# Edge-filter loop: the second of each step's four filter columns moves from VectorE to ScalarE, with its bias added by TensorE

A Trainium2 kernel in raw Bass, reviewed for correctness before it was run.

## The reference

~~~python
import numpy as np
import jax
import jax.numpy as jnp
def _softmax(x, axis=-1):
    return jax.nn.softmax(x, axis=axis)
def _gelu(x):
    return jax.nn.gelu(x, approximate=True)
def _silu(x):
    return jax.nn.silu(x)
def _sigmoid(x):
    return jax.nn.sigmoid(x)
def _layernorm(x, axis=-1, eps=1e-05):
    m = jnp.mean(x, axis=axis, keepdims=True)
    v = jnp.var(x, axis=axis, keepdims=True)
    return (x - m) / jnp.sqrt(v + eps)
def _scatter_add(tgt, idx, src, axis=0):
    return tgt.at[idx].add(src)
def _segment_sum(src, seg, n):
    return jax.ops.segment_sum(src, seg, n)
kernel_name = 'mk_gps_d1_gnn_r8_44b1e4'
def setup_inputs(seed: int=0):
    np.random.seed(seed)
    _w = jnp.asarray
    def _rec_inputs():
        import jax
        import jax.numpy as jnp
        _gk = jax.random.key(seed)
        x = -0.0006008 + 1.001 * jax.random.normal(jax.random.fold_in(_gk, 1), (1250, 512), jnp.float32)
        src = jax.random.randint(jax.random.fold_in(_gk, 2), (40000,), 0, 1250, jnp.int32)
        dst = jax.random.randint(jax.random.fold_in(_gk, 3), (40000,), 0, 1250, jnp.int32)
        _o = jnp.argsort(dst, stable=True)
        src = src[_o]
        dst = dst[_o]
        edge_attr_20 = jax.random.uniform(jax.random.fold_in(_gk, 12), (40000, 20), jnp.float32, 0.0, 0.999999)
        edge_attr_3 = -0.0005747 + 0.998114 * jax.random.normal(jax.random.fold_in(_gk, 13), (40000, 3), jnp.float32)
        edge_weight = jax.random.uniform(jax.random.fold_in(_gk, 14), (40000,), jnp.float32, 0.0, 0.999973)
        return (x, src, dst, edge_attr_20, edge_attr_3, edge_weight)
    x, src, dst, edge_attr_20, edge_attr_3, edge_weight = _rec_inputs()
    def _L0_gnn_setup():
        import jax, jax.numpy as jnp
        import numpy as np
        N_ATOMS = 625
        N_EDGES = 6250
        C = 128
        F = 128
        N_RBF = 20
        LOG2 = float(np.log(2.0))
        Y0 = float(1.0 / np.sqrt(4.0 * np.pi))
        Y1_SCALE = float(np.sqrt(3.0 / (4.0 * np.pi)))
        def shifted_softplus(x):
            return jax.nn.softplus(x) - LOG2
        def _forward(x, idx_i, idx_j, f_ij, rcut_ij, r_ij, W_in2f_s, W_in2f_v, Wf1, bf1, Wf2, bf2, W1_s, W1_v, W2_s, W2_v):
            n = x.shape[0]
            e = r_ij.shape[0]
            xs = x[:, :C] @ (W_in2f_s / np.sqrt(C))
            xv = jnp.einsum('nci,cf->nfi', x[:, C:].reshape(n, C, 3), W_in2f_v) / np.sqrt(C)
            sj = xs[idx_j]
            vj = xv[idx_j]
            u = r_ij / jnp.linalg.norm(r_ij, axis=-1, keepdims=True)
            Yv = Y1_SCALE * u
            o0a = sj * Y0
            o0b = jnp.einsum('efi,ei->ef', vj, Yv) / np.sqrt(3.0)
            s2 = jnp.stack([o0a, o0b], axis=-1).reshape(e, 2 * F)
            ova = sj[:, :, None] * Yv[:, None, :]
            ovb = vj * Y0
            v2 = jnp.stack([ova, ovb], axis=2)
            w1 = jnp.cross(vj, Yv[:, None, :]) / np.sqrt(2.0)
            ax, ay, az = (vj[..., 0], vj[..., 1], vj[..., 2])
            bx, by, bz = (Yv[:, None, 0], Yv[:, None, 1], Yv[:, None, 2])
            t = jnp.stack([(ax * by + ay * bx) / np.sqrt(2.0), (ay * bz + az * by) / np.sqrt(2.0), (2.0 * az * bz - ax * bx - ay * by) / np.sqrt(6.0), (az * bx + ax * bz) / np.sqrt(2.0), (ax * bx - ay * by) / np.sqrt(2.0)], axis=-1)
            h = shifted_softplus(f_ij @ Wf1 + bf1)
            W = (h @ Wf2 + bf2) * rcut_ij[:, None]
            m_s = s2 * W[:, :2 * F]
            m_v = (v2.reshape(e, 2 * F, 3) * W[:, 2 * F:4 * F, None]).reshape(e, 6 * F)
            m_w = (w1 * W[:, 4 * F:5 * F, None]).reshape(e, 3 * F)
            m_t = (t * W[:, 5 * F:6 * F, None]).reshape(e, 5 * F)
            x_ij = jnp.concatenate([m_s, m_v, m_w, m_t], axis=1)
            agg = jax.ops.segment_sum(x_ij, idx_i, num_segments=n)
            S = agg[:, :2 * F] @ (W1_s / np.sqrt(2 * F))
            V = jnp.einsum('nmi,mc->nci', agg[:, 2 * F:8 * F].reshape(n, 2 * F, 3), W1_v) / np.sqrt(2 * F)
            S = shifted_softplus(S)
            S = S @ (W2_s / np.sqrt(C))
            V = jnp.einsum('nci,cd->ndi', V, W2_v) / np.sqrt(C)
            return jnp.concatenate([S, V.reshape(n, 3 * C)], axis=1)
        key = jax.random.key(seed)
        ks = jax.random.split(key, 16)
        f32 = jnp.float32
        x = jax.random.normal(ks[0], (N_ATOMS, 4 * C), f32)
        idx_i = jnp.sort(jax.random.randint(ks[1], (N_EDGES,), 0, N_ATOMS))
        idx_j = jax.random.randint(ks[2], (N_EDGES,), 0, N_ATOMS)
        f_ij = jax.random.uniform(ks[3], (N_EDGES, N_RBF), f32)
        rcut_ij = jax.random.uniform(ks[4], (N_EDGES,), f32)
        r_ij = jax.random.normal(ks[5], (N_EDGES, 3), f32)
        W_in2f_s = jax.random.normal(ks[6], (C, F), f32)
        W_in2f_v = jax.random.normal(ks[7], (C, F), f32)
        Wf1 = jax.random.normal(ks[8], (N_RBF, F), f32) / np.sqrt(N_RBF)
        bf1 = 0.1 * jax.random.normal(ks[9], (F,), f32)
        Wf2 = jax.random.normal(ks[10], (F, 6 * F), f32) / np.sqrt(F)
        bf2 = 0.1 * jax.random.normal(ks[11], (6 * F,), f32)
        W1_s = jax.random.normal(ks[12], (2 * F, C), f32)
        W1_v = jax.random.normal(ks[13], (2 * F, C), f32)
        W2_s = jax.random.normal(ks[14], (C, C), f32)
        W2_v = jax.random.normal(ks[15], (C, C), f32)
        return dict(x=x, idx_i=idx_i, idx_j=idx_j, f_ij=f_ij, rcut_ij=rcut_ij, r_ij=r_ij, W_in2f_s=W_in2f_s, W_in2f_v=W_in2f_v, Wf1=Wf1, bf1=bf1, Wf2=Wf2, bf2=bf2, W1_s=W1_s, W1_v=W1_v, W2_s=W2_s, W2_v=W2_v)
    _L0_gnn_all = _L0_gnn_setup()
    _L0_gnn_in = {k: v for k, v in _L0_gnn_all.items() if k in ('W_in2f_s', 'W_in2f_v', 'Wf1', 'bf1', 'Wf2', 'bf2', 'W1_s', 'W1_v', 'W2_s', 'W2_v')}
    del _L0_gnn_all
    def _L0_mix_setup():
        import jax, jax.numpy as jnp
        import numpy as np
        HEADS = 8
        DIM_HEAD = 64
        key = jax.random.key(seed)
        ks = jax.random.split(key, 6)
        dim = 512
        inner = HEADS * DIM_HEAD
        x = jax.random.normal(ks[0], (4, 512, dim), dtype=jnp.float32)
        s = 1.0 / np.sqrt(dim)
        Wq = jax.random.normal(ks[1], (dim, inner), dtype=jnp.float32) * s
        Wk = jax.random.normal(ks[2], (dim, inner), dtype=jnp.float32) * s
        Wv = jax.random.normal(ks[3], (dim, inner), dtype=jnp.float32) * s
        Wo = jax.random.normal(ks[4], (inner, dim), dtype=jnp.float32) * (1.0 / np.sqrt(inner))
        bo = jax.random.normal(ks[5], (dim,), dtype=jnp.float32) * 0.01
        return {'x': x, 'Wq': Wq, 'Wk': Wk, 'Wv': Wv, 'Wo': Wo, 'bo': bo}
    _L0_mix_all = _L0_mix_setup()
    _L0_mix_in = {k: v for k, v in _L0_mix_all.items() if k in ('Wq', 'Wk', 'Wv', 'Wo', 'bo')}
    del _L0_mix_all
    def _L0_ffn_setup():
        import jax, jax.numpy as jnp
        import numpy as np
        B, C, IN_LEN, OUT_LEN, E, TOP_K, N_I = (1, 1024, 512, 512, 8, 2, 16)
        key = jax.random.key(seed)
        ks = jax.random.split(key, 8)
        w = lambda k, shape, sc=0.02: jax.random.normal(k, shape, dtype=jnp.float32) * sc
        return {'x': jax.random.normal(ks[0], (B, C, IN_LEN), dtype=jnp.float32), 'Ins_tk': jax.random.normal(ks[1], (B, N_I, OUT_LEN), dtype=jnp.float32), 'gate_w': w(ks[2], (IN_LEN, E)), 'expert_w': w(ks[3], (E, IN_LEN, OUT_LEN)), 'expert_b': jnp.zeros((E, OUT_LEN), dtype=jnp.float32), 'gamma_w': w(ks[4], (E, OUT_LEN)), 'beta_w': w(ks[5], (E, OUT_LEN, OUT_LEN)), 'rmod_w': w(ks[6], (OUT_LEN, E))}
    _L0_ffn_all = _L0_ffn_setup()
    _L0_ffn_in = {k: v for k, v in _L0_ffn_all.items() if k in ('Ins_tk', 'gate_w', 'expert_w', 'expert_b', 'gamma_w', 'beta_w', 'rmod_w')}
    del _L0_ffn_all
    return {'x': x, 'src': src, 'dst': dst, 'edge_attr_20': edge_attr_20, 'edge_attr_3': edge_attr_3, 'edge_weight': edge_weight, 'L0_gnn_W_in2f_s': _L0_gnn_in['W_in2f_s'], 'L0_gnn_W_in2f_v': _L0_gnn_in['W_in2f_v'], 'L0_gnn_Wf1': _L0_gnn_in['Wf1'], 'L0_gnn_bf1': _L0_gnn_in['bf1'], 'L0_gnn_Wf2': _L0_gnn_in['Wf2'], 'L0_gnn_bf2': _L0_gnn_in['bf2'], 'L0_gnn_W1_s': _L0_gnn_in['W1_s'], 'L0_gnn_W1_v': _L0_gnn_in['W1_v'], 'L0_gnn_W2_s': _L0_gnn_in['W2_s'], 'L0_gnn_W2_v': _L0_gnn_in['W2_v'], 'L0_mix_Wq': _L0_mix_in['Wq'], 'L0_mix_Wk': _L0_mix_in['Wk'], 'L0_mix_Wv': _L0_mix_in['Wv'], 'L0_mix_Wo': _L0_mix_in['Wo'], 'L0_mix_bo': _L0_mix_in['bo'], 'L0_ffn_Ins_tk': _L0_ffn_in['Ins_tk'], 'L0_ffn_gate_w': _L0_ffn_in['gate_w'], 'L0_ffn_expert_w': _L0_ffn_in['expert_w'], 'L0_ffn_expert_b': _L0_ffn_in['expert_b'], 'L0_ffn_gamma_w': _L0_ffn_in['gamma_w'], 'L0_ffn_beta_w': _L0_ffn_in['beta_w'], 'L0_ffn_rmod_w': _L0_ffn_in['rmod_w']}
def reference(x, src, dst, edge_attr_20, edge_attr_3, edge_weight, L0_gnn_W_in2f_s, L0_gnn_W_in2f_v, L0_gnn_Wf1, L0_gnn_bf1, L0_gnn_Wf2, L0_gnn_bf2, L0_gnn_W1_s, L0_gnn_W1_v, L0_gnn_W2_s, L0_gnn_W2_v, L0_mix_Wq, L0_mix_Wk, L0_mix_Wv, L0_mix_Wo, L0_mix_bo, L0_ffn_Ins_tk, L0_ffn_gate_w, L0_ffn_expert_w, L0_ffn_expert_b, L0_ffn_gamma_w, L0_ffn_beta_w, L0_ffn_rmod_w):
    import jax
    import jax.numpy as jnp
    def _L0_gnn_ref(x, idx_i, idx_j, f_ij, rcut_ij, r_ij, W_in2f_s, W_in2f_v, Wf1, bf1, Wf2, bf2, W1_s, W1_v, W2_s, W2_v):
        import jax, jax.numpy as jnp
        import numpy as np
        N_ATOMS = 625
        N_EDGES = 6250
        C = 128
        F = 128
        N_RBF = 20
        LOG2 = float(np.log(2.0))
        Y0 = float(1.0 / np.sqrt(4.0 * np.pi))
        Y1_SCALE = float(np.sqrt(3.0 / (4.0 * np.pi)))
        def shifted_softplus(x):
            return jax.nn.softplus(x) - LOG2
        def _forward(x, idx_i, idx_j, f_ij, rcut_ij, r_ij, W_in2f_s, W_in2f_v, Wf1, bf1, Wf2, bf2, W1_s, W1_v, W2_s, W2_v):
            n = x.shape[0]
            e = r_ij.shape[0]
            xs = x[:, :C] @ (W_in2f_s / np.sqrt(C))
            xv = jnp.einsum('nci,cf->nfi', x[:, C:].reshape(n, C, 3), W_in2f_v) / np.sqrt(C)
            sj = xs[idx_j]
            vj = xv[idx_j]
            u = r_ij / jnp.linalg.norm(r_ij, axis=-1, keepdims=True)
            Yv = Y1_SCALE * u
            o0a = sj * Y0
            o0b = jnp.einsum('efi,ei->ef', vj, Yv) / np.sqrt(3.0)
            s2 = jnp.stack([o0a, o0b], axis=-1).reshape(e, 2 * F)
            ova = sj[:, :, None] * Yv[:, None, :]
            ovb = vj * Y0
            v2 = jnp.stack([ova, ovb], axis=2)
            w1 = jnp.cross(vj, Yv[:, None, :]) / np.sqrt(2.0)
            ax, ay, az = (vj[..., 0], vj[..., 1], vj[..., 2])
            bx, by, bz = (Yv[:, None, 0], Yv[:, None, 1], Yv[:, None, 2])
            t = jnp.stack([(ax * by + ay * bx) / np.sqrt(2.0), (ay * bz + az * by) / np.sqrt(2.0), (2.0 * az * bz - ax * bx - ay * by) / np.sqrt(6.0), (az * bx + ax * bz) / np.sqrt(2.0), (ax * bx - ay * by) / np.sqrt(2.0)], axis=-1)
            h = shifted_softplus(f_ij @ Wf1 + bf1)
            W = (h @ Wf2 + bf2) * rcut_ij[:, None]
            m_s = s2 * W[:, :2 * F]
            m_v = (v2.reshape(e, 2 * F, 3) * W[:, 2 * F:4 * F, None]).reshape(e, 6 * F)
            m_w = (w1 * W[:, 4 * F:5 * F, None]).reshape(e, 3 * F)
            m_t = (t * W[:, 5 * F:6 * F, None]).reshape(e, 5 * F)
            x_ij = jnp.concatenate([m_s, m_v, m_w, m_t], axis=1)
            agg = jax.ops.segment_sum(x_ij, idx_i, num_segments=n)
            S = agg[:, :2 * F] @ (W1_s / np.sqrt(2 * F))
            V = jnp.einsum('nmi,mc->nci', agg[:, 2 * F:8 * F].reshape(n, 2 * F, 3), W1_v) / np.sqrt(2 * F)
            S = shifted_softplus(S)
            S = S @ (W2_s / np.sqrt(C))
            V = jnp.einsum('nci,cd->ndi', V, W2_v) / np.sqrt(C)
            return jnp.concatenate([S, V.reshape(n, 3 * C)], axis=1)
        return _forward(x, idx_i, idx_j, f_ij, rcut_ij, r_ij, W_in2f_s, W_in2f_v, Wf1, bf1, Wf2, bf2, W1_s, W1_v, W2_s, W2_v)
    def _L0_mix_ref(x, Wq, Wk, Wv, Wo, bo):
        import jax, jax.numpy as jnp
        import numpy as np
        HEADS = 8
        DIM_HEAD = 64
        b, n, _ = x.shape
        h, d = (HEADS, DIM_HEAD)
        q = (x @ Wq).reshape(b, n, h, d).transpose(0, 2, 1, 3)
        k = (x @ Wk).reshape(b, n, h, d).transpose(0, 2, 1, 3)
        v = (x @ Wv).reshape(b, n, h, d).transpose(0, 2, 1, 3)
        q = jax.nn.softmax(q, axis=-1)
        k = jax.nn.softmax(k, axis=-1)
        context = jnp.einsum('bhnd,bhne->bhde', k, v)
        out = jnp.einsum('bhnd,bhde->bhne', q, context)
        out = out.transpose(0, 2, 1, 3).reshape(b, n, h * d)
        return out @ Wo + bo
    def _L0_ffn_ref(x, Ins_tk, gate_w, expert_w, expert_b, gamma_w, beta_w, rmod_w):
        import jax, jax.numpy as jnp
        import numpy as np
        B, C, IN_LEN, OUT_LEN, E, TOP_K, N_I = (1, 1024, 512, 512, 8, 2, 16)
        Bx, Cx, L = x.shape
        xf = x.reshape(-1, L)
        ins = Ins_tk[0]
        router_gamma = jnp.mean(ins @ rmod_w, axis=0)
        logits = xf @ gate_w + router_gamma
        probs = jax.nn.softmax(logits.astype(jnp.float32), axis=-1)
        rw, sel = jax.lax.top_k(probs, TOP_K)
        combine = jnp.sum(jax.nn.one_hot(sel, E, dtype=rw.dtype) * rw[..., None], axis=1)
        gam = jnp.mean(ins @ gamma_w.T, axis=0)
        bet = jnp.einsum('nh,ehd->ed', ins, beta_w) / N_I
        eo = jnp.einsum('nl,eld->end', xf, expert_w) + expert_b[:, None, :]
        mod = gam[:, None, None] * eo + bet[:, None, :]
        out = jnp.einsum('ne,end->nd', combine, mod)
        return out.reshape(Bx, Cx, OUT_LEN)
    xn = _layernorm(x, axis=-1)
    x = x + _L0_gnn_ref(xn, src, dst, edge_attr_20, edge_weight, edge_attr_3, L0_gnn_W_in2f_s, L0_gnn_W_in2f_v, L0_gnn_Wf1, L0_gnn_bf1, L0_gnn_Wf2, L0_gnn_bf2, L0_gnn_W1_s, L0_gnn_W1_v, L0_gnn_W2_s, L0_gnn_W2_v) + _L0_mix_ref(xn[None], L0_mix_Wq, L0_mix_Wk, L0_mix_Wv, L0_mix_Wo, L0_mix_bo)[0]
    x = x + _L0_ffn_ref(_layernorm(x, axis=-1)[None], L0_ffn_Ins_tk, L0_ffn_gate_w, L0_ffn_expert_w, L0_ffn_expert_b, L0_ffn_gamma_w, L0_ffn_beta_w, L0_ffn_rmod_w)[0]
    return x
_drawn_inputs = setup_inputs
def setup_inputs(seed=0):
    import zlib
    import numpy as np
    out = dict(_drawn_inputs(seed))
    spreads = {'L0_ffn_expert_b': (0.0, 0.8)}
    factors = {'L0_mix_bo': 6.336,
     'L0_ffn_expert_w': 3.934,
     'L0_ffn_gamma_w': 5.064,
     'L0_ffn_rmod_w': 4.401}
    for name, (base, spread) in spreads.items():
        noise = np.random.default_rng([zlib.crc32(name.encode()), seed]).standard_normal(out[name].shape)
        drawn = base * np.exp(spread * noise) if base else spread * noise
        out[name] = jnp.asarray(drawn.astype(out[name].dtype))
    for name, factor in factors.items():
        out[name] = (out[name] * factor).astype(out[name].dtype)
    return out
~~~

## The kernel before

This version passed the check below.

Parts that the change does not touch are left out, as marked.

~~~python
from contextlib import ExitStack
import numpy as np
import concourse.bass as bass
from concourse import mybir
F32 = mybir.dt.float32
F32R = mybir.dt.float32r
BF16 = mybir.dt.bfloat16
I32 = mybir.dt.int32
ALU = mybir.AluOpType
ACT = mybir.ActivationFunctionType
AX_X = mybir.AxisListType.X
ds = bass.ds
P = 128
GROUP = 512
TPQ = GROUP // P
QPI = 4
STEP = 4
RING = 4
EPS = 1e-5
def upto(i, per, j):
    return i * per + (j + 1)
def whole(i, s, n):
    return i * (QPI * n) + (s + 1) * n
def real(count):
    return not isinstance(count, int) or count >= 1
def gps_layer(nc, x, src, dst, edge_attr_20, edge_attr_3, edge_weight, W_in2f_s, W_in2f_v, Wf1, bf1, Wf2, bf2,
              W1_s, W1_v, W2_s, W2_v, Wq, Wk, Wv, Wo, bo, Ins_tk, gate_w, expert_w, expert_b, gamma_w, beta_w,
              rmod_w, out):
    N, D = x.shape
    E, R = edge_attr_20.shape
    C = W_in2f_s.shape[0]
    KD = D // P
    NB = 10
    NT = N // NB
    HEADS, DH = 8, 64
    X8, OUT = expert_w.shape[0], expert_w.shape[2]
    NI = Ins_tk.shape[1]
    GROUPS = (E + NB * (GROUP - 1)) // GROUP
    GROUPS = -(-GROUPS // QPI) * QPI
    NCOL = GROUPS * TPQ
    FULL = E // P
    REM = E - FULL * P
    RC1 = FULL + 1
    SPARE = NCOL - FULL
    REC = 4 * C + 8
    COLS = RING * STEP
    STEPS = -(-RC1 // STEP)
    LOOPED = STEPS * STEP
    MSG = 8 * C
    Y0 = float(1.0 / np.sqrt(4.0 * np.pi))
    assert NB * NT == N and NT <= P and C == P and RC1 <= LOOPED <= NCOL and REM % 32 == 0 and OUT == D
    rec_dram = nc.dram_tensor("edge_records", [NCOL * P, REC], F32, kind="Internal").ap()
    tab_dram = nc.dram_tensor("node_table", [N, 4 * C], F32, kind="Internal").ap()
    ctx = ExitStack()
    with ctx:
        def sb(name, shape, dt=F32):
            return ctx.enter_context(nc.sbuf_tensor(name, shape, dt))
        def sem(name):
            return ctx.enter_context(nc.semaphore(name))
        def sems(name, n):
            return [sem(f"{name}{k}") for k in range(n)]
        PS = ctx.enter_context(nc.psum_tensor("PS", [P, 8, 512], F32))
        X = sb("X", [P, NB, D])
# ... lines 64 to 99 left out
        WE_SLOTS = 3
# ... lines 101 to 103 left out
        RR = sb("RR", [P, r2_words + r1_words])
# ... lines 105 to 128 left out
        hT = r2(2 * 512).rearrange("p (h n) -> p h n", h=2)
        Fst = r2(2 * STEP * P).rearrange("p (h c r) -> p h c r", h=2, r=P)
        b2_rows = r2(4 * C)
        we = R2[:, 0:WE_SLOTS * KD * OUT].rearrange("p (e k n) -> p e k n", e=WE_SLOTS, k=KD)
# ... lines 133 to 146 left out
        KN = c1(NB * D).rearrange("p (t n) -> p t n", t=NB)
        VN = c1(NB * D).rearrange("p (t n) -> p t n", t=NB)
        QT = c1(KD * NB * NT).rearrange("p (t k n) -> p t k n", t=NB, k=KD)
        wo = c1(KD * D).rearrange("p (k n) -> p k n", k=KD)
        c1_late = c1.at
        XN = c1(2 * D).rearrange("p (s n) -> p s n", s=2)
        XT = c1(2 * KD * NT).rearrange("p (s k n) -> p s k n", s=2, k=KD)
        TAB = c1(2 * D).rearrange("p (s n) -> p s n", s=2)
        QW = c1(D)
        wsv = c1(2 * C).rearrange("p (w n) -> p w n", w=2)
        MO = wqkv[:, 0, :, :]
# ... lines 158 to 160 left out
        ZW, ZPAD = 96, 104
# ... lines 162 to 172 left out
        acc = R1[:, acc_at:r1_words]
        wf2_high = rounded("wf2_high", (2 * KD + 1) * D, [P, 4, C])
        wf2_low = rounded("wf2_low", (2 * KD + 2) * D, [P, 4, C])
        c2 = Carve((2 * KD + 3) * D)
        ST = c2(COLS * REC).rearrange("p (s r) -> p s r", r=REC)
        idxst = c2(COLS).bitcast(I32)
        h_high = rounded("h_high", c2.at, [P, 2, 512])
        h_low = rounded("h_low", c2.at + 1024, [P, 2, 512])
        c2(2048)
        wf1_high = rounded("wf1_high", c2.at, [P, P])
# ... lines 183 to 185 left out
        RBS, GBS, MBS, OHS, PSS = 6, 5, 2, 3, 4
        GROWS, MROWS = 5, 7
# ... lines 188 to 192 left out
        GB = below(GBS * TPQ * GROWS * C).rearrange("p (s t k n) -> p s t k n", s=GBS, t=TPQ, k=GROWS)
        RB = below(RBS * TPQ * REC).rearrange("p (s t r) -> p s t r", s=RBS, t=TPQ)
        OH = below(OHS * TPQ * P).rearrange("p (s t n) -> p s t n", s=OHS, t=TPQ)
        MB = below(MBS * TPQ * MROWS * C).rearrange("p (s t k n) -> p s t k n", s=MBS, t=TPQ, k=MROWS)
        c4 = Carve()
        AT = c4(2 * 8 * P).rearrange("p (s k n) -> p s k n", s=2, k=8)
        S1 = c4(2 * 4 * P).rearrange("p (s k n) -> p s k n", s=2, k=4)
        sz = c4(2 * P).rearrange("p (s n) -> p s n", s=2)
        XF = c4(2 * D).rearrange("p (s n) -> p s n", s=2)
# ... lines 202 to 268 left out
        wf2_h, wf2_l = sem("wf2_high_ready"), sem("wf2_low_ready")
        w_psum, w_act, w_dve = sem("filter_psum"), sem("filter_by_act"), sem("filter_by_dve")
        b2_psum, b2_ready = sem("b2_psum"), sem("b2_rows_ready")
        scattered = sems("step_scattered", RING)
        indirect_turn = sem("indirect_turn")
        rec_in = sems("record_in", RBS)
# ... lines 275 to 289 left out
        xf_even, xf_odd, xfT_psum = sem("xf_even_ready"), sem("xf_odd_ready"), sem("xfT_psum")
        xT_h, xT_l = sem("xT_high_ready"), sem("xT_low_ready")
        logitT_psum, logitT_ready = sem("logitT_psum"), sem("logitT_ready")
        logit_psum, shift_ready, prob_exp = sem("logit_psum"), sem("logits_shifted"), sem("logits_exp")
        comb_ready, combT_psum, combT_ready, bias_psum = (sem("combine_ready"), sem("combineT_psum"),
                                                          sem("combineT_ready"), sem("expert_bias_psum"))
        eo_psum, eo_used = sem("expert_psum"), sem("expert_used")
        bias_added = sem("expert_bias_added")
        o_out = sem("output_stored")
        block = ctx.enter_context(nc.Block())
        row_parts = (slice(0, NT // 16 * 16), slice(NT // 16 * 16, NT))
        quads = [(t, min(4, NB - t)) for t in range(0, NB, 4)]
        XF_SPREAD = NB - 3
        def xf_bank(t):
            return 7 if t < XF_SPREAD else (0, 1, 7)[t - XF_SPREAD]
        MO_STEP = 1
        MI_STEP = MO_STEP + KD
        GAM_STEP = MI_STEP + 1
        Y_STEP = GAM_STEP + 1
        BETA_STEP = Y_STEP + KD * NB
        BETA_PER = 2
        BB_STEP = BETA_STEP + X8 * KD // BETA_PER
        ZERO_STEP = BB_STEP + 1
        GOFF_STEP = GAM_STEP + 3
        ZERO_PARTS = 10
        assert ZERO_STEP + ZERO_PARTS <= STEPS
        def landed(c):
            return 16 * STEP * len(range(c, STEPS, RING))
        def exists(i, c):
            return not isinstance(i, int) or RING * i + c < STEPS
        def columns_of(i, c):
            first = (i * RING + c) * STEP
            return slice(first, first + STEP) if isinstance(i, int) else ds(first, STEP)
        @block.sync
        def _(sp):
            xv = x.rearrange("(t p) d -> p t d", p=NT)
            for ts, s in zip((slice(0, 2), slice(2, NB)), x_in):
                for rows in row_parts:
                    sp.dma_start(X[rows, ts, :], xv[rows, ts, :]).then_inc(s, 16)
            sp.dma_start(wsv[:, 0, :], W_in2f_s).then_inc(wsv_in, 16)
            sp.dma_start(wsv[:, 1, :], W_in2f_v).then_inc(wsv_in, 16)
            for w, (wt, s) in enumerate(zip((Wq, Wk, Wv), wqkv_in)):
                if w == 1:
                    sp.wait_ge(edge_in, 16 * 6)
                sp.dma_start(wqkv[:, w, 0, :], wt[0:C, :]).then_inc(s, 16)
                sp.dma_start(wqkv[:, w, 1:KD, :], wt[C:D, :].rearrange("(c i) n -> c i n", i=3)).then_inc(s, 16)
            sp.dma_start(wo, Wo.rearrange("(k p) n -> p k n", p=P)).then_inc(wo_in, 16)
            sp.dma_start(w1s[:, :, :], W1_s.rearrange("(f a) c -> f a c", a=2)).then_inc(w12_in, 16)
            sp.dma_start(w1v[:, :, :], W1_v.rearrange("(f a) c -> f a c", a=2)).then_inc(w12_in, 16)
            sp.dma_start(w2s[:, :], W2_s).then_inc(w12_in, 16)
            sp.dma_start(w2v[:, :], W2_v).then_inc(w12_in, 16)
            sp.dma_start(gate[:, :, :], gate_w.rearrange("(k p) e -> p k e", p=P)).then_inc(w12_in, 16)
            for t in range(NB):
# ... lines 343 to 353 left out
            for e in range(X8):
                if e >= 4:
                    sp.wait_ge(beta_used, e - 3)
                sp.dma_start(bslot[e % 4], beta_w[e].rearrange("(k p) n -> p k n", p=P)).then_inc(beta_in[e % 4], 16)
            for c in range(RING):
                sp.wait_ge(scattered[c], landed(c))
            sp.wait_ge(empty_scattered, 16 * (NCOL - LOOPED))
# ... lines 361 to 388 left out
        def _(pool):
            steps = [0]
            def step(ins):
                steps[0] += 1
                ins.then_inc(pool_step, 1)
                pool.wait_ge(pool_step, steps[0])
            g = nc.gpsimd
            g.memset(srci[:, :], 0)
            g.memset(dsti[:, :], 0)
            g.memset(rraw[:, :, :], 1.0).then_inc(edge_zero, 1)
            pool.wait_ge(edge_zero, 1)
            g.dma_start(rraw[:, 0:FULL, :], edge_attr_3[0:P * FULL, :].rearrange("(p c) i -> p c i", p=P))\
                .then_inc(edge_in, 16)
# ... lines 402 to 423 left out
            g.iota(goff[:, :], pattern=[[1, GROUPS]], base=0, channel_multiplier=0).then_inc(consts, 1)
            pool.wait_ge(edge_zero, 2)
            g.dma_start(rcut[:, 0:FULL], edge_weight[0:P * FULL].rearrange("(p c) -> p c", p=P)).then_inc(rcut_in, 16)
            g.dma_start(rcut[0:REM, FULL:RC1], edge_weight.rearrange("(n o) -> n o", o=1)[P * FULL:E, :])\
                .then_inc(rcut_in, 16)
            g.dma_start(wf2raw, Wf2[:, 0:4 * C]).then_inc(wf_in, 16)
            g.dma_start(b2raw, bf2.rearrange("(o n) -> o n", o=1)[:, 0:4 * C].to_broadcast([3, 4 * C]))\
                .then_inc(b2_in, 16)
            g.dma_start(wf1[0:R, :], Wf1).then_inc(wf_in, 16)
            g.dma_start(wf1[R:R + 1, :], bf1.rearrange("(o n) -> o n", o=1)).then_inc(wf_in, 16)
            g.dma_start(wf1[32:32 + R, :], Wf1).then_inc(wf_in, 16)
            pool.wait_ge(b2_parts, 1)
            for k in range(3):
                g.dma_start(b2s[k:k + 1, :, :].rearrange("p k n -> p (k n)"), b2p[k][k:k + 1, :])\
                    .then_inc(b2_placed, 16)
            pool.wait_ge(v_psum, 1)
            g.dma_start(Fe[:, 0:FULL, :], edge_attr_20[0:P * FULL, :].rearrange("(p c) r -> p c r", p=P))\
                .then_inc(f_in, 16)
            g.dma_start(Fe[0:REM, FULL, :], edge_attr_20[P * FULL:E, :]).then_inc(f_in, 16)
            pool.wait_ge(places_ready, 1)
            g.memset(empty, 0.0).then_inc(empty_ready, 1)
            pool.wait_ge(empty_ready, 1)
            for c in range(LOOPED, NCOL):
                g.indirect_dma_start(out=rec_dram, out_offset=bass.IndirectOffsetOnAxis(ap=posi[:, c:c + 1], axis=0),
                                     in_=empty, in_offset=None).then_inc(empty_scattered, 16)
            def scatter(i, c):
                for j in range(c * STEP, (c + 1) * STEP):
                    if j % STEP == 0:
                        pool.wait_ge(w_act, upto(i, RING, c))
                    else:
                        pool.wait_ge(w_dve, upto(i, RING * (STEP - 1), c * (STEP - 1) + j % STEP - 1))
                    pool.wait_ge(staged, upto(i, RING, c))
                    pool.sem_inc(indirect_turn, 1)
                    place = bass.IndirectOffsetOnAxis(ap=idxst[:, j:j + 1], axis=0)
                    g.indirect_dma_start(out=rec_dram, out_offset=place,
                                         in_=ST[:, j, :], in_offset=None).then_inc(scattered[c], 16)
            for m in range(STEPS):
                scatter(m // RING, m % RING)
            for q in range(GROUPS):
                pool.wait_ge(rec_in[q % RBS], 16 * (q // RBS + 1))
                if q >= GBS:
                    pool.wait_ge(pc_ready, (q - GBS + 1) * TPQ)
                    pool.wait_ge(summed, (q - GBS + 1) * TPQ)
                pool.sem_inc(indirect_turn, 1)
                for t in range(TPQ):
                    idx = RB[:, q % RBS, t, 4 * C + 4:4 * C + 5].bitcast(I32)
                    g.indirect_dma_start(out=GB[:, q % GBS, t, 1:5, :].rearrange("p k n -> p (k n)"), out_offset=None,
                                         in_=tab_dram, in_offset=bass.IndirectOffsetOnAxis(ap=idx, axis=0))\
                        .then_inc(gathered[q % GBS], 16)
            for t in range(NB):
                r, w = rstd[0:NT, t:t + 1], newton[0:NT, t:t + 1]
                pool.wait_ge(std2_ready, t + 1)
                step(g.tensor_tensor(w, r, r, ALU.mult))
                step(g.tensor_tensor(w, w, var_eps[0:NT, t:t + 1], ALU.mult))
                step(g.tensor_scalar(w, w, -0.5, 1.5, ALU.mult, ALU.add))
                g.tensor_tensor(r, r, w, ALU.mult).then_inc(rstd2_ready, 1)
                if t % 2 == 0:
                    pool.wait_ge(rstd2_ready, t + 1)
                    if t >= 2:
                        pool.wait_ge(xfT_psum, t - 1)
                    g.tensor_scalar(XF[0:NT, 0, :], X[0:NT, t, :], aggr[0:NT, t, 0:1], r, ALU.subtract, ALU.mult)\
                        .then_inc(xf_even, 1)
        @block.scalar
        def _(act):
            a = nc.scalar
            def std_of(ts, part):
                act.wait_ge(var_ready, part + 1)
                a.activation(rstd[0:NT, ts], var_eps[0:NT, ts], ACT.Sqrt).then_inc(std_ready, 1)
            def evac_xT(t):
                act.wait_ge(xT_psum, t + 1)
                if t >= 2:
                    act.wait_ge(v_psum, t - 1)
                a.activation(XT[:, t % 2, :, :].rearrange("p k n -> p (k n)"), PS[:, t % 2, 0:KD * NT], ACT.Copy)\
                    .then_inc(xT_ready, 1)
            std_of(slice(0, 2), 0)
# ... lines 499 to 503 left out
            for t in range(NB):
# ... lines 505 to 507 left out
                if t >= 2:
                    act.wait_ge(tab_out[t % 2], 32 * (t // 2))
                a.activation(TAB[0:NT, t % 2, :], PS[0:NT, 2, :], ACT.Copy, scale=Y0 / float(np.sqrt(C)))\
                    .then_inc(tab_ready, 1)
                act.wait_ge(q_shift, t + 1)
# ... lines 513 to 515 left out
                act.wait_ge(v_psum, t + 1)
                a.activation(VN[0:NT, t, :], PS[0:NT, 5, :], ACT.Copy).then_inc(v_ready, 1)
                act.wait_ge(qT_psum, t + 1)
                a.activation(QT[:, t, :, :].rearrange("p k n -> p (k n)"), PS[:, 6, 0:KD * NT], ACT.Copy)\
                    .then_inc(qT_ready, 1)
            act.wait_ge(ctx_psum, 1)
            act.wait_ge(ctx_zero, 1)
            for hh in range(2):
                r = slice(hh * DH, (hh + 1) * DH)
                a.activation(ctxT[r, :, hh * DH:(hh + 1) * DH],
                             PS[r, 7, :].rearrange("p (k n) -> p k n", k=KD)[:, :, hh * DH:(hh + 1) * DH], ACT.Copy)\
                    .then_inc(ctx_ready, 1)
            act.wait_ge(wf_in, 64)
            a.activation(wf1_high[:, :], wf1[:, :], ACT.Copy).then_inc(wf2_h, 1)
            a.activation(wf2_high[:, :, :], wf2[:, :, :], ACT.Copy).then_inc(wf2_h, 1)
            act.wait_ge(b2_psum, 1)
            a.activation(b2_rows, PS[:, 3, :], ACT.Copy).then_inc(b2_ready, 1)
            def radial(i, c):
                m = i * RING + c
                act.wait_ge(f_used, m + 1)
                if real(m - 1):
                    act.wait_ge(z_psum, m - 1)
                a.activation(fT[:, c % 2, :], PS[:, 0, :], ACT.Copy).then_inc(fT_ready, 1)
            def log_part(i, c):
                m = i * RING + c
                h = c % 2
                act.wait_ge(z_psum, m + 1)
                if real(m - 1):
                    act.wait_ge(h_ready, m - 1)
                a.activation(tz[:, h, :], PS[:, 1 + h, :], ACT.Abs).then_inc(log_stage, 1)
                act.wait_ge(log_stage, m * 3 + 1)
                a.activation(tz[:, h, :], tz[:, h, :], ACT.Exp, scale=-1.0).then_inc(log_stage, 1)
                act.wait_ge(log_stage, m * 3 + 2)
                a.activation(tz[:, h, :], tz[:, h, :], ACT.Ln, bias=half[:, 0:1], scale=0.5).then_inc(log_stage, 1)
            def high(i, c):
                m = i * RING + c
                act.wait_ge(h_ready, m + 1)
                if real((m - 1) * STEP):
                    act.wait_ge(w_psum, (m - 1) * STEP)
                a.activation(h_high[:, c % 2, :], hT[:, c % 2, :], ACT.Copy).then_inc(hh_ready, 1)
            def first_column(i, c):
                m = i * RING + c
                act.wait_ge(w_psum, m * STEP + 1)
                act.wait_ge(staged, m + 1)
                a.activation(ST[:, c * STEP, 0:4 * C], PS[:, 3, :], ACT.Copy).then_inc(w_act, 1)
            def filters(i, c):
                if exists(i, c + 1):
                    high(i, c + 1)
                first_column(i, c)
                if exists(i, c + 3):
                    log_part(i, c + 3)
                if exists(i, c + 4):
                    radial(i, c + 4)
            radial(0, 0)
            radial(0, 1)
            log_part(0, 0)
            radial(0, 2)
            log_part(0, 1)
            radial(0, 3)
            log_part(0, 2)
            high(0, 0)
            for m in range(STEPS):
                filters(m // RING, m % RING)
            def direction_products(q):
                act.wait_ge(g_ready, q + 1)
                for t in range(TPQ):
                    if q >= MBS:
                        act.wait_ge(summed, (q - MBS) * TPQ + t + 1)
                    for k in range(3):
                        last = a.activation(MB[:, q % MBS, t, k:k + 5:4, :], GB[:, q % GBS, t, 0:k + 3:k + 2, :],
                                            ACT.Copy, scale=RB[:, q % RBS, t, 4 * C + k:4 * C + k + 1])
                    last.then_inc(pc_ready, 1)
            for q in range(GROUPS):
                direction_products(q)
            def evac_sums(t):
                act.wait_ge(aT_psum, t + 1)
                if t >= 2:
                    act.wait_ge(sv_psum, t - 1)
                for b in range(2):
                    last = a.activation(AT[:, t % 2, 4 * b:4 * b + 4, 0:NT],
                                        PS[:, 4 * (t % 2) + b, 0:4 * NT].rearrange("p (k n) -> p k n", n=NT), ACT.Copy)
                last.then_inc(aT_ready, 1)
            def ssp_part(t):
# ... lines 599 to 603 left out
                a.activation(S1[:, h, 1:4, 0:NT], PS[:, 4 * h + 2, NT:4 * NT].rearrange("p (k n) -> p k n", n=NT),
                             ACT.Copy).then_inc(v1_ready, 1)
                act.wait_ge(s_abs, 2 * t + 1)
                a.activation(sz[:, h, 0:NT], sz[:, h, 0:NT], ACT.Exp, scale=-1.0).then_inc(s_abs, 1)
                act.wait_ge(s_abs, 2 * t + 2)
                a.activation(sz[:, h, 0:NT], sz[:, h, 0:NT], ACT.Ln, bias=half[:, 0:1], scale=0.5).then_inc(s_ln, 1)
            def split_high(e):
                act.wait_ge(we_in[e % WE_SLOTS], 16 * (e // WE_SLOTS + 1))
                if e >= 2:
                    act.wait_ge(eo_psum, (e - 1) * NB)
                a.activation(we_high[:, e % 2, :, :], we[:, e % WE_SLOTS, :, :], ACT.Copy).then_inc(we_split_h, 1)
            def inverse_std(t):
                act.wait_ge(var2_ready, t + 1)
# ... lines 617 to 619 left out
            def xT_high_part(t):
                act.wait_ge(xfT_psum, t + 1)
                a.activation(xT_high[:, :, t * NT:(t + 1) * NT],
                             PS[:, xf_bank(t), 0:KD * NT].rearrange("p (k n) -> p k n", k=KD),
                             ACT.Copy).then_inc(xT_h, 1)
            act.wait_ge(summed, NCOL)
            a.activation(gate_high[:, :, :], gate[:, :, :], ACT.Copy).then_inc(gate_h, 1)
            evac_sums(0)
            for t in range(NB + 4):
# ... lines 629 to 638 left out
            for q, (t0, n) in enumerate(quads):
                act.wait_ge(logitT_psum, q + 1)
                a.activation(comb_t[0:X8, t0:t0 + n, :], PS[0:X8, 3 + q, 0:n * NT].rearrange("p (t n) -> p t n", t=n),
                             ACT.Copy).then_inc(logitT_ready, 1)
            act.wait_ge(shift_ready, 1)
            a.activation(prob[0:NT], prob[0:NT], ACT.Exp).then_inc(prob_exp, 1)
            split_high(1)
            for q, (t0, n) in enumerate(quads):
                act.wait_ge(combT_psum, q + 1)
                a.activation(comb_t[0:X8, t0:t0 + n, :],
                             PS[0:X8, (0, 1, 3)[q], 0:n * NT].rearrange("p (t n) -> p t n", t=n),
                             ACT.Copy).then_inc(combT_ready, 1)
            for e in range(2, X8):
                split_high(e)
        @block.vector
        def _(dve):
            v = nc.vector
            steps = [0]
            def step(ins):
                steps[0] += 1
                ins.then_inc(dve_step, 1)
                dve.wait_ge(dve_step, steps[0])
            def statistics(ts, part):
                dve.wait_ge(x_in[part], 32)
                for t in ts:
                    last = v.bn_stats(stats[0:NT, t, :], X[0:NT, t, :])
# ... lines 665 to 670 left out
                step(v.tensor_copy(mean[0:NT, cols], aggr[0:NT, cols, 0]))
            def inverse_root(ts, part):
                cols = slice(ts[0], ts[-1] + 1)
                dve.wait_ge(std_ready, part + 1)
                step(v.reciprocal(rstd[0:NT, cols], rstd[0:NT, cols]))
            def normal(t):
# ... lines 677 to 805 left out
            def stage_f(i, c):
                m = i * RING + c
                if real(m - 1):
                    dve.wait_ge(f_used, m - 1)
                v.tensor_copy(Fst[:, c % 2, :, 0:R].bitcast(F32R), Fe[:, columns_of(i, c), :]).then_inc(f_high, 1)
            def stage_f_low(i, c):
                m = i * RING + c
                dve.wait_ge(f_high, m + 1)
                v.tensor_tensor(Fst[:, c % 2, :, 32:32 + R], Fe[:, columns_of(i, c), :], Fst[:, c % 2, :, 0:R],
                                ALU.subtract).then_inc(f_staged, 1)
            def stage(i, c):
                cols = columns_of(i, c)
                if real(i):
                    dve.wait_ge(scattered[c], i * (16 * STEP))
                v.tensor_copy(ST[:, c * STEP:(c + 1) * STEP, 4 * C:REC], meta[:, cols, :])
                v.tensor_copy(idxst[:, c * STEP:(c + 1) * STEP], posi[:, cols]).then_inc(staged, 1)
            def hidden(i, c):
                m = i * RING + c
                h = c % 2
                dve.wait_ge(log_stage, m * 3 + 3)
                if real(m - 1):
                    dve.wait_ge(hh_ready, m - 1)
                    dve.wait_ge(hl_ready, m - 1)
                v.scalar_tensor_tensor(hT[:, h, :], PS[:, 1 + h, :], 0.0, tz[:, h, :], ALU.max, ALU.add)\
                    .then_inc(h_ready, 1)
            def low(i, c):
                m = i * RING + c
                h = c % 2
                dve.wait_ge(hh_ready, m + 1)
                if real((m - 1) * STEP):
                    dve.wait_ge(w_psum, (m - 1) * STEP)
                v.tensor_tensor(h_low[:, h, :], hT[:, h, :], h_high[:, h, :].bitcast(F32), ALU.subtract)\
                    .then_inc(hl_ready, 1)
            def column(i, c, j):
                m = i * RING + c
                dve.wait_ge(w_psum, m * STEP + j + 1)
                v.tensor_tensor(ST[:, c * STEP + j, 0:4 * C], PS[:, 3 + j, :], b2_rows, ALU.add)\
                    .then_inc(w_dve, 1)
            def context_bias(k):
                dve.wait_ge(mo_psum, k + 1)
# ... lines 846 to 875 left out
                                                ALU.is_ge, ALU.add))
                step(v.tensor_scalar(goff[:, :], tB[:, 0:GROUPS], float(MSG), None, ALU.mult))
            def zero_sums(n):
                words = NB * MSG // ZERO_PARTS
                v.memset(acc[:, n * words:(n + 1) * words], 0.0).then_inc(acc_zero, 1)
            def filters(m):
                i, c = divmod(m, RING)
                if MO_STEP < m <= MO_STEP + KD:
                    context_bias(m - MO_STEP - 1)
                elif m == MI_STEP + 1:
                    router_parts()
                elif m == GAM_STEP + 1:
                    router_rows()
                elif Y_STEP + KD <= m <= Y_STEP + KD * NB and (m - Y_STEP) % KD == 0:
                    add_mix((m - Y_STEP) // KD - 1)
                elif m == GOFF_STEP:
                    group_offsets()
                elif m == BB_STEP:
                    expert_rows()
                elif ZERO_STEP <= m < ZERO_STEP + ZERO_PARTS:
                    zero_sums(m - ZERO_STEP)
                stage(i, c)
                if exists(i, c + 2):
                    hidden(i, c + 2)
                if exists(i, c + 1):
                    low(i, c + 1)
                column(i, c, 1)
                if exists(i, c + 5):
                    stage_f(i, c + 5)
                column(i, c, 2)
                if exists(i, c + 5):
                    stage_f_low(i, c + 5)
                column(i, c, 3)
            dve.wait_ge(f_in, 32)
            stage_f(0, 0)
            stage_f(0, 1)
            stage_f_low(0, 0)
            stage_f_low(0, 1)
            stage_f(0, 2)
            stage_f_low(0, 2)
            dve.wait_ge(wf2_h, 2)
            v.tensor_tensor(wf1_low[:, :], wf1[:, :], wf1_high[:, :].bitcast(F32), ALU.subtract).then_inc(wf2_l, 1)
            stage_f(0, 3)
            stage_f_low(0, 3)
            v.tensor_tensor(wf2_low[:, :, :], wf2[:, :, :], wf2_high[:, :, :].bitcast(F32), ALU.subtract)\
                .then_inc(wf2_l, 1)
            hidden(0, 0)
            hidden(0, 1)
            stage_f(0, 4)
            stage_f_low(0, 4)
            dve.wait_ge(b2_ready, 1)
            low(0, 0)
            for m in range(STEPS):
                filters(m)
            def scalar_parts(q):
# ... lines 931 to 936 left out
            def onehot_of(q, t):
                if q >= OHS and t == 0:
                    dve.wait_ge(summed, (q - OHS + 1) * TPQ)
                rec = RB[:, q % RBS, t, 4 * C:REC]
# ... lines 941 to 960 left out
            def flush(q):
# ... lines 962 to 967 left out
                v.tensor_tensor(dst_ap, dst_ap, PS[0:NT, b:b + 2, :].rearrange("p b n -> p (b n)"), ALU.add)\
                    .then_inc(flushed, 1)
            for c in range(RING):
                dve.wait_ge(scattered[c], landed(c))
            dve.wait_ge(acc_zero, ZERO_PARTS)
# ... lines 973 to 1029 left out
            for t in range(NB + 4):
# ... lines 1031 to 1034 left out
                if t < NB:
                    add_gnn(t)
                if 2 <= t < NB + 2 and t % 2:
                    normal2_odd(t - 2)
                if t == 5:
# ... lines 1040 to 1064 left out
            for e in range(X8):
                for t in range(NB):
# ... lines 1067 to 1075 left out
                    if e == 1:
                        dve.wait_ge(bias_psum, t + 1)
                        dve.wait_ge(eo_used, n + 1)
                        v.tensor_tensor(X[0:NT, t, :], X[0:NT, t, :], PS[0:NT, t % 2, :], ALU.add)\
                            .then_inc(bias_added, 1)
                    if t == 2 and 1 <= e < X8 - 1:
                        split_low(e + 1)
        @block.tensor
        def _(pe):
# ... lines 1085 to 1170 left out
            def beta(e, k):
                if e == 0 and k == 0:
                    pe.wait_ge(mix_added, NB)
                if k == 0:
                    pe.wait_ge(beta_in[e % 4], 16 * (e // 4 + 1))
                last = te.matmul(PS[0:ZW, 7, :], z_mi[:, k, X8 - 1 - e:X8 - 1 - e + ZW], bslot[e % 4][:, k, :],
                                 start=(e == 0 and k == 0), stop=(e == X8 - 1 and k == KD - 1))
                if k == KD - 1:
                    last.then_inc(beta_used, 1)
            def transposes(i, c):
                m = i * RING + c
                pe.wait_ge(f_staged, m + 1)
                if real(m):
                    pe.wait_ge(fT_ready, m)
                for j in range(STEP):
                    last = te.transpose(PS[:, 0, j * P:(j + 1) * P], Fst[:, c % 2, j, :], ident[:, :])
                last.then_inc(f_used, 1)
            def layer1(i, c):
                m = i * RING + c
                pe.wait_ge(fT_ready, m + 1)
                if real(m - 1):
                    pe.wait_ge(h_ready, m - 1)
                te.matmul(PS[:, 1 + c % 2, :], wf1_high[:, :], fT[:, c % 2, :], start=True, stop=False)
                te.matmul(PS[:, 1 + c % 2, :], wf1_low[:, :], fT[:, c % 2, :], start=False, stop=True)\
                    .then_inc(z_psum, 1)
            pe.wait_ge(b2_placed, 48)
            b2_parts3 = b2s[:, :, :].rearrange("p k n -> p (k n)")
            te.matmul(PS[:, 3, :], ones3[:, :], b2_parts3, start=True, stop=True).then_inc(b2_psum, 1)
            transposes(0, 0)
            transposes(0, 1)
            pe.wait_ge(wf2_l, 1)
            layer1(0, 0)
            transposes(0, 2)
            layer1(0, 1)
            transposes(0, 3)
            layer1(0, 2)
            pe.wait_ge(b2_ready, 1)
            pe.wait_ge(wf2_l, 2)
            def layer2(i, c, j):
                m = i * RING + c
                if j == 0:
                    pe.wait_ge(hl_ready, m + 1)
                if real(m) and j == 0:
                    pe.wait_ge(w_act, m)
                elif real(m):
                    pe.wait_ge(w_dve, (m - 1) * (STEP - 1) + j)
                edges = slice(j * P, (j + 1) * P)
                if j == 0:
                    te.matmul(PS[:, 3, :], ones3[:, :], b2_parts3, start=True, stop=False)
                for part, weights in ((h_high, wf2_high), (h_high, wf2_low), (h_low, wf2_high)):
                    last = te.matmul(PS[:, 3 + j, :], part[:, c % 2, edges],
                                     weights[:, :, :].rearrange("p k n -> p (k n)"),
                                     start=(j > 0 and weights is wf2_high and part is h_high), stop=part is h_low)
                last.then_inc(w_psum, 1)
            def filters(m):
                i, c = divmod(m, RING)
                layer2(i, c, 0)
                if exists(i, c + 3):
                    layer1(i, c + 3)
                layer2(i, c, 1)
                if exists(i, c + 4):
                    transposes(i, c + 4)
                layer2(i, c, 2)
                layer2(i, c, 3)
                if MO_STEP <= m < MO_STEP + KD:
                    context_wo(m - MO_STEP)
                elif m == MI_STEP:
                    router_inputs()
                elif m == GAM_STEP:
                    router_gamma()
                elif Y_STEP <= m < BETA_STEP:
                    mix((m - Y_STEP) // KD, (m - Y_STEP) % KD)
                elif BETA_STEP <= m < BB_STEP:
                    for n in range(BETA_PER):
                        beta(((m - BETA_STEP) * BETA_PER + n) // KD, ((m - BETA_STEP) * BETA_PER + n) % KD)
            for m in range(STEPS):
                filters(m)
            pe.wait_ge(h_ready, STEPS)
            pe.wait_ge(fT_ready, STEPS)
            pe.wait_ge(w_act, STEPS)
            pe.wait_ge(w_dve, STEPS * (STEP - 1))
            def sums(q):
                b = 2 * (q % PSS)
                pe.wait_ge(onehot, (q + 1) * TPQ)
                pe.wait_ge(d_ready, q + 1)
                if q >= PSS:
                    pe.wait_ge(flushed, q - PSS + 1)
                for t in range(TPQ):
                    te.matmul(PS[0:NT, b, :], OH[:, q % OHS, t, 0:NT],
                              GB[:, q % GBS, t, 1:5, :].rearrange("p k n -> p (k n)"),
                              start=(t == 0), stop=(t == TPQ - 1))
                pe.wait_ge(b_ready, q + 1)
                for t in range(TPQ):
                    te.matmul(PS[0:NT, b + 1, :], OH[:, q % OHS, t, 0:NT],
                              MB[:, q % MBS, t, 0:4, :].rearrange("p k n -> p (k n)"),
                              start=(t == 0), stop=(t == TPQ - 1)).then_inc(summed, 1)
            for q in range(GROUPS):
                sums(q)
            def transpose_sums(t):
                if t >= 2:
                    pe.wait_ge(aT_ready, t - 1)
                for k in range(8):
                    last = te.transpose(PS[:, 4 * (t % 2) + k // 4, (k % 4) * NT:(k % 4 + 1) * NT],
                                        acc[0:NT, t * MSG + k * C:t * MSG + (k + 1) * C], idn)
                last.then_inc(aT_psum, 1)
            def first_mixing(t):
                h, bank = t % 2, 4 * (t % 2) + 2
# ... lines 1278 to 1362 left out
_INS = ["x", "src", "dst", "edge_attr_20", "edge_attr_3", "edge_weight", "L0_gnn_W_in2f_s", "L0_gnn_W_in2f_v",
# ... lines 1364 to 1366 left out
def kernel(**inputs):
# ... lines 1368 to 1371 left out
    for name in _INS:
        a = np.ascontiguousarray(inputs[name])
        arrays[f"in_{name}"] = a
        args.append(nc.dram_tensor(f"in_{name}", a.shape, mybir.dt.from_np(a.dtype), kind="ExternalInput").ap())
    shape = tuple(np.shape(inputs["x"]))
    args.append(nc.dram_tensor("out_0", shape, F32, kind="ExternalOutput").ap())
# ... lines 1378 to 1380 left out
~~~

## The change

Each step of the edge-filter loop leaves four filter columns in PSUM banks 3 to 6, and these must be copied into the record ring before they are scattered. The change gives ScalarE two of the four columns and leaves VectorE two, so that VectorE has less to do per step. ScalarE only copies, so its columns get the second-layer bias from a small ones-by-bias matmul ahead of the three split-precision products. The counts on `w_act` and `w_dve` are rewritten in terms of `ACT_COLS` and `DVE_COLS`.

~~~diff
--- before.py
+++ after.py
@@ -312,8 +312,10 @@
         ZERO_STEP = BB_STEP + 1
         GOFF_STEP = GAM_STEP + 3
         ZERO_PARTS = 10
         assert ZERO_STEP + ZERO_PARTS <= STEPS
+        ACT_COLS = 2
+        DVE_COLS = STEP - ACT_COLS
         def landed(c):
             return 16 * STEP * len(range(c, STEPS, RING))
         def exists(i, c):
             return not isinstance(i, int) or RING * i + c < STEPS
@@ -447,12 +449,12 @@
                 g.indirect_dma_start(out=rec_dram, out_offset=bass.IndirectOffsetOnAxis(ap=posi[:, c:c + 1], axis=0),
                                      in_=empty, in_offset=None).then_inc(empty_scattered, 16)
             def scatter(i, c):
                 for j in range(c * STEP, (c + 1) * STEP):
-                    if j % STEP == 0:
-                        pool.wait_ge(w_act, upto(i, RING, c))
+                    if j % STEP < ACT_COLS:
+                        pool.wait_ge(w_act, (i * RING + c) * ACT_COLS + j % STEP + 1)
                     else:
-                        pool.wait_ge(w_dve, upto(i, RING * (STEP - 1), c * (STEP - 1) + j % STEP - 1))
+                        pool.wait_ge(w_dve, (i * RING + c) * DVE_COLS + j % STEP - ACT_COLS + 1)
                     pool.wait_ge(staged, upto(i, RING, c))
                     pool.sem_inc(indirect_turn, 1)
                     place = bass.IndirectOffsetOnAxis(ap=idxst[:, j:j + 1], axis=0)
                     g.indirect_dma_start(out=rec_dram, out_offset=place,
@@ -552,19 +554,20 @@
                 act.wait_ge(h_ready, m + 1)
                 if real((m - 1) * STEP):
                     act.wait_ge(w_psum, (m - 1) * STEP)
                 a.activation(h_high[:, c % 2, :], hT[:, c % 2, :], ACT.Copy).then_inc(hh_ready, 1)
-            def first_column(i, c):
+            def column(i, c, j):
                 m = i * RING + c
-                act.wait_ge(w_psum, m * STEP + 1)
+                act.wait_ge(w_psum, m * STEP + j + 1)
                 act.wait_ge(staged, m + 1)
-                a.activation(ST[:, c * STEP, 0:4 * C], PS[:, 3, :], ACT.Copy).then_inc(w_act, 1)
+                a.activation(ST[:, c * STEP + j, 0:4 * C], PS[:, 3 + j, :], ACT.Copy).then_inc(w_act, 1)
             def filters(i, c):
                 if exists(i, c + 1):
                     high(i, c + 1)
-                first_column(i, c)
+                column(i, c, 0)
                 if exists(i, c + 3):
                     log_part(i, c + 3)
+                column(i, c, 1)
                 if exists(i, c + 4):
                     radial(i, c + 4)
             radial(0, 0)
             radial(0, 1)
@@ -898,9 +901,8 @@
                 if exists(i, c + 2):
                     hidden(i, c + 2)
                 if exists(i, c + 1):
                     low(i, c + 1)
-                column(i, c, 1)
                 if exists(i, c + 5):
                     stage_f(i, c + 5)
                 column(i, c, 2)
                 if exists(i, c + 5):
@@ -1209,19 +1211,19 @@
             def layer2(i, c, j):
                 m = i * RING + c
                 if j == 0:
                     pe.wait_ge(hl_ready, m + 1)
-                if real(m) and j == 0:
-                    pe.wait_ge(w_act, m)
+                if real(m) and j < ACT_COLS:
+                    pe.wait_ge(w_act, (m - 1) * ACT_COLS + j + 1)
                 elif real(m):
-                    pe.wait_ge(w_dve, (m - 1) * (STEP - 1) + j)
+                    pe.wait_ge(w_dve, (m - 1) * DVE_COLS + j - ACT_COLS + 1)
                 edges = slice(j * P, (j + 1) * P)
-                if j == 0:
+                if j < ACT_COLS:
                     te.matmul(PS[:, 3, :], ones3[:, :], b2_parts3, start=True, stop=False)
                 for part, weights in ((h_high, wf2_high), (h_high, wf2_low), (h_low, wf2_high)):
                     last = te.matmul(PS[:, 3 + j, :], part[:, c % 2, edges],
                                      weights[:, :, :].rearrange("p k n -> p (k n)"),
-                                     start=(j > 0 and weights is wf2_high and part is h_high), stop=part is h_low)
+                                     start=(j >= ACT_COLS and weights is wf2_high and part is h_high), stop=part is h_low)
                 last.then_inc(w_psum, 1)
             def filters(m):
                 i, c = divmod(m, RING)
                 layer2(i, c, 0)
@@ -1246,10 +1248,10 @@
             for m in range(STEPS):
                 filters(m)
             pe.wait_ge(h_ready, STEPS)
             pe.wait_ge(fT_ready, STEPS)
-            pe.wait_ge(w_act, STEPS)
-            pe.wait_ge(w_dve, STEPS * (STEP - 1))
+            pe.wait_ge(w_act, STEPS * ACT_COLS)
+            pe.wait_ge(w_dve, STEPS * DVE_COLS)
             def sums(q):
                 b = 2 * (q % PSS)
                 pe.wait_ge(onehot, (q + 1) * TPQ)
                 pe.wait_ge(d_ready, q + 1)
~~~

## The check

The check is the build for the chip, then a run in the instruction-level simulator with its race detector on. The run must end, and the outputs must be finite and agree with the reference within bounds. The ways it can end:

A. it passes
B. a data race: two accesses to the same memory (SBUF, PSUM or DRAM) that nothing orders, a PSUM bank conflict among them
C. a semaphore race: a wait that different increments can meet, or an increment or clear that is not ordered with a wait and can change what the wait sees
D. deadlock or hang: instructions wait on each other for ever, whether the build finds the cycle, the simulator stops, or the run times out
E. NaN or inf turns up in an output or on the way
F. wrong values: finite, but they differ from the reference by more than the check allows
G. a read of memory that was never written or still holds another tile's data, or an access out of bounds
H. the build refuses the kernel: no space, an operand or instruction that the hardware rules do not allow, or a check of the builder such as low-precision accumulation
I. the chip stops the program with an error

## The review, before the run

Sizes: E = 40000, so FULL = 312, RC1 = 313 and STEPS = 79. Each step m uses PSUM banks 3 + j for j = 0..3.

**Semaphore counts**
- `w_act` now rises twice per step. Pool waits for `(i * RING + c) * ACT_COLS + j % STEP + 1`, which is 2m+1 and 2m+2. This matches ScalarE's order of column 0, then column 1.
- `w_dve` rises twice per step. Pool waits for 2m+1 at j=2 and 2m+2 at j=3, which is correct.
- PE reuses a bank after `(m - 1) * ACT_COLS + j + 1` or `(m - 1) * DVE_COLS + j - ACT_COLS + 1`. Each names the previous evacuation of bank 3 + j.
- The tail waits are 158 and 158, equal to the increments. `w_psum` still rises four times per step.

**Deadlock**
- ScalarE's `column(i, c, 1)` needs `w_psum` 4m+2.
- PE gets there after `layer1` of step m+3, which needs `fT_ready` m+4 and `h_ready` m+2. Both come from ScalarE's and VectorE's previous trip.
- `log_part` of step m+3 needs only that same `layer1`. No cycle found.

**Record ring**
- ScalarE writes `ST[:, c * STEP + j, 0:4 * C]` after `staged` m+1, and `stage` itself waits for `scattered[c]`. The added column is covered.
- Its metadata words are disjoint from the columns ScalarE writes.

**PSUM banks in `layer2` (least trust)**
- The guard became `if j < ACT_COLS:`, but the matmul under it still reads `te.matmul(PS[:, 3, :], ones3[:, :], b2_parts3, start=True, stop=False)`. The destination is bank 3 for j=1 as well, while the products go to `PS[:, 3 + j, :]`, which is bank 4.
- At j=1 PE therefore overwrites bank 3, which holds the finished column 0 of the same step. ScalarE reads it in `column(i, c, 0)`, released by `w_psum` 4m+1.
- Before that write, PE waits only for `w_act` ≥ (m-1)·2+2 = 2m, meaning column 1 of step m-1 is out. The read of column 0 of step m raises `w_act` to 2m+1, and nobody waits for that here.
- At m=0, `real(0)` is false, so there is no wait at all.
- The `layer1` call in between waits for `fT_ready` m+4, signalled by `radial` in ScalarE's trip m-1 (the prologue for m=0). It also waits for `h_ready` m+2, signalled by VectorE before column 0 of step m must be read. Neither orders the ScalarE read before the PE write.
- ScalarE also runs `high(i, c + 1)` before column 0, so the read can easily come late. PE write against ScalarE read of one bank and quadrant is unordered from the first step. The Trainium skill's PSUM page describes this pairing as a collision.

**Values behind the race**
- For j=1, `start=(j >= ACT_COLS and ...)` is false for all three products, so nothing opens bank 4.
- They add to whatever the bank holds where written-bits are set: first leftovers of earlier work, then every earlier step's column 1. The bias never arrives.
- If column 0 is read late, it holds the bare bias.
- So the outputs would also be wrong, or NaN if some partitions of bank 4 were never written. ScalarE reads bank 4 only after bank 3, so the race should be reported before those values are consumed.

**Other points**
- Shapes and dtypes of the moved copy match the old column 0.
- VectorE columns 2 and 3 still open with `start=True` and add `b2_rows`.
- No extra space or new operand form is used, so a build refusal is unlikely.

Chances: A 1%, B 87%, C 1%, D 1%, E 3%, F 4%, G 1%, H 1%, I 1%.

Forecast: B

## The result

The version read memory that it had not written, or went out of bounds.

~~~text
RuntimeError: Attempt to read data for psum tensor PS (id: 1) accessed memory that's partially uninitialized
~~~

## The repair

A later version passed the same check. Against the failing version:

~~~diff
--- before.py
+++ after.py
@@ -1212,19 +1212,19 @@
                 m = i * RING + c
                 if j == 0:
                     pe.wait_ge(hl_ready, m + 1)
                 if real(m) and j < ACT_COLS:
                     pe.wait_ge(w_act, (m - 1) * ACT_COLS + j + 1)
                 elif real(m):
                     pe.wait_ge(w_dve, (m - 1) * DVE_COLS + j - ACT_COLS + 1)
                 edges = slice(j * P, (j + 1) * P)
                 if j < ACT_COLS:
-                    te.matmul(PS[:, 3, :], ones3[:, :], b2_parts3, start=True, stop=False)
+                    te.matmul(PS[:, 3 + j, :], ones3[:, :], b2_parts3, start=True, stop=False)
                 for part, weights in ((h_high, wf2_high), (h_high, wf2_low), (h_low, wf2_high)):
                     last = te.matmul(PS[:, 3 + j, :], part[:, c % 2, edges],
                                      weights[:, :, :].rearrange("p k n -> p (k n)"),
                                      start=(j >= ACT_COLS and weights is wf2_high and part is h_high), stop=part is h_low)
                 last.then_inc(w_psum, 1)
             def filters(m):
                 i, c = divmod(m, RING)
                 layer2(i, c, 0)
                 if exists(i, c + 3):
~~~

## Why

**The fault.** In `layer2` the guard was widened to two columns, `if j < ACT_COLS:`, but the matmul under it kept its literal bank:

`te.matmul(PS[:, 3, :], ones3[:, :], b2_parts3, start=True, stop=False)`

For j=0 that is the column's own bank. For j=1 the three products go to `PS[:, 3 + j, :]`, bank 4, while the bias matmul again opens bank 3.

The products cannot open bank 4 themselves. Their flag became `start=(j >= ACT_COLS and weights is wf2_high and part is h_high)`, which is false for all three at j=1. So no matmul of `layer2` starts a group in bank 4. All three products are writes without the start flag onto what earlier code left there.

**How the message arises.** It names the tensor `PS`, no bank and no instruction. The bank follows by elimination among the places the change touches:
- Bank 3 was written on all partitions and columns by the `b2_psum` matmul, and is opened again with `start=True`.
- Banks 5 and 6 are columns 2 and 3, whose first product has `start=True`.
- Of these four, bank 4 is the only one read or accumulated without being opened in `layer2`.

The word "partially" fits a bank that an earlier phase filled only in part. NT is 1250 / 10 = 125, and the printed earlier uses of other banks cover 125 of 128 partitions (`PS[0:NT, 5, :]`) or 500 of 512 columns (`PS[:, 6, 0:KD * NT]`). Bank 4's own earlier writers are in left-out lines, so which part was missing is not settled.

The likely read is the accumulation by a start-less product on TensorE. ScalarE's copy of column 1 is released by `w_psum` only after the three products have written all 128 partitions and 512 columns of bank 4. The message does not name the instruction.

**A second consequence.** The same line lets TensorE overwrite bank 3 while ScalarE may still have column 0 of that step to read. At j=1 `layer2` waits only for `w_act` at (m - 1)·2 + 2 = 2m, and the copy of column 0 raises it to 2m + 1. At m=0 `layer2` has no wait there. The waits of the `layer1` call in between are met by work that does not depend on that copy. No run above reports this race; the run ended on the uninitialised read.

**The repair.** The only changed line makes the destination `PS[:, 3 + j, :]`. At j=1 the bias matmul then opens bank 4 over the full width with `start=True`. The three products accumulate onto the bias, so no stale or unwritten element is read.

Bank 3 is left alone at j=1. The existing wait `(m - 1) * ACT_COLS + j + 1` now guards the bank actually written, because it names the previous step's copy out of bank 3 + j. This is a cure: it restores both the missing bias and the ordering, and the later version passed the check.

The rewritten `w_act` and `w_dve` counts, Pool's waits, ScalarE's `column` and the tail waits are unchanged by the repair and have nothing to do with the fault. The `start=` expression is also unchanged; it is right once the bias matmul opens the same bank.

## On a chip

Yes, by the Trainium skill's PSUM page: a matmul without the start flag adds to whatever the bank holds where its written-bits are set, with no error, so column 1 would carry earlier steps' sums, with leftovers where the bits were already set, and lack its bias. The same page says that a TensorE write overlapping a ScalarE read of one bank and quadrant raises a collision error and spoils the data, which the unordered write to bank 3 allows. No chip run is shown.

## The review in hindsight

The review found the line and both consequences but chose B, and gave G only 1%. The step that went wrong is "ScalarE reads bank 4 only after bank 3, so the race should be reported before those values are consumed."

It treated ScalarE's copy as the only consumer of bank 4. A matmul without `start` may itself read the old contents, and TensorE issues those products directly after the stray bias matmul, with no wait on ScalarE's read of bank 3. It also assumed, unchecked, that the race detector speaks before the check for unwritten memory.

The review had the needed fact: "nothing opens bank 4". It then put unwritten partitions under NaN, although, as the run showed, this simulator refuses such a read outright. The printed slices `PS[0:NT, 5, :]` and `PS[:, 6, 0:KD * NT]`, with NT = 125, suggested that neighbouring banks were used only in part before the loop. That made an uninitialised read a serious candidate for the first report.

## What to carry to other kernels

When a branch written for one index is widened to several, re-derive every literal bank, slot and offset inside it. For each PSUM bank, name the one matmul that opens its accumulation group, and check that it targets the same bank as the products that follow. A group with no opener can accumulate onto old or unwritten contents, and a stray opener can damage another bank that the existing waits do not guard. When one line causes several faults, count an accumulating matmul as a possible first reader before deciding which fault is reported first.
